# A change to a kernel

A Trainium2 kernel in raw Bass. Each change is traced through the code before it is run; then its result is given, and at the end why.

## The inputs

From the reference program:

~~~python
kernel_name = 'mk_dlrm_tower_d1_rec_r8_0c36bf'
~~~

The reference program's inputs, by name, type and shape:

~~~text
dense_ctx: float32 [2048, 16]
ids: int32 [2048, 16]
tbl_0: float32 [12500, 16]
tbl_1: float32 [1250, 16]
tbl_2: float32 [1000, 16]
tbl_3: float32 [1250, 16]
tbl_4: float32 [12500, 16]
tbl_5: float32 [125000, 16]
tbl_6: float32 [125000, 16]
tbl_7: float32 [125000, 16]
tbl_8: float32 [1250, 16]
tbl_9: float32 [1000, 16]
tbl_10: float32 [12500, 16]
tbl_11: float32 [1000, 16]
tbl_12: float32 [1250, 16]
tbl_13: float32 [12500, 16]
tbl_14: float32 [1250, 16]
tbl_15: float32 [1250, 16]
r_x0: float32 [2048, 39, 16]
W_top1: float32 [272, 512]
b_top1: float32 [512]
W_top2: float32 [512, 256]
b_top2: float32 [256]
W_top3: float32 [256, 1]
L0_rec_w: float32 [16, 16, 16]
L0_rec_alpha: float32 [624, 16]
L0_rec_hv: float32 [16, 16, 1]
~~~

## The kernel

This version passes the check below. Parts that the changes do not touch are left out, as marked.

~~~python
from contextlib import ExitStack
import numpy as np
import concourse.bass as bass
from concourse import mybir
F32 = mybir.dt.float32
F32R = mybir.dt.float32r
F16 = mybir.dt.float16
BF16 = mybir.dt.bfloat16
I32 = mybir.dt.int32
ALU = mybir.AluOpType
ACT = mybir.ActivationFunctionType
AX_X = mybir.AxisListType.X
P = 128
VOCAB = [12500, 1250, 1000, 1250, 12500, 125000, 125000, 125000, 1250, 1000, 12500, 1000, 1250, 12500, 1250, 1250]
B, F, H, D, K = 2048, 39, 16, 16, 16
S = len(VOCAB)
E = S * D
# ... lines 18 to 38 stand in the diff
MC = J // 2
NC = MC + 1
EXW = MC * P + P
XLP = (NC + 1) // 2
N1, N2 = 512, 256
DC = 16
def first_value(f):
    return BLOCK * f // REP
def spread_runs():
    runs = []
    for lo, hi in ((0, FM), (FM, F)):
        for odd in (0, 1):
            fs = list(range(lo + odd, hi, 2))
            while fs:
                n = 1
                while n < len(fs) and first_value(fs[n]) == first_value(fs[0]) + 13 * n:
                    n += 1
                n -= n > 1 and first_value(fs[n - 1]) + J > E
                width = min(J, E - first_value(fs[0]))
                runs.append((fs[0], n, first_value(fs[0]), width))
# ... lines 59 to 85 stand in the diff
    e = np.arange(F * BLOCK).reshape(F, D, D)
    first = np.array([first_value(f) for f in range(F)])[:, None, None, None]
    slot = (e[:, :, None, :] // REP) == first + np.arange(J)[None, None, :, None]
    slot_mask = np.zeros((F8 * 8, D, P), np.float32)
    slot_mask[0:F] = slot.reshape(F, D, P)
    slot_mask = slot_mask.reshape(F8, P, P).transpose(1, 0, 2).reshape(P, F8 * P)
# ... lines 92 to 100 stand in the diff
            return ctx.enter_context(nc.sbuf_tensor(name, shape, dt))
        def sem(name):
            return ctx.enter_context(nc.semaphore(name))
        ident = sb("ident", [P, P])
        warm = sb("warm", [P, 2])
        ids_sb = sb("ids_sb", [P, TILES, S], I32)
        e_all = sb("e_all", [P, TILES * E])
        spread = sb("spread", [P, 2, TPG, EXW])
        x0_main = sb("x0_main", [P, 2, HP, GB])
        x0_last = sb("x0_last", [P, 2, HP, GB])
        prod = sb("prod", [P, NC, HP, GB])
        coef = sb("coef", [P, NC, HP, 2 * K])
        z_sb = sb("z_sb", [P, 2, 2, GB])
        h1_sb = sb("h1_sb", [P, N1 // P, GB])
        h2_sb = sb("h2_sb", [P, N2 // P, GB])
        y_sb = sb("y_sb", [P, GROUPS, GB // 4])
        dense_sb = sb("dense_sb", [P, B], F32R)
        w1z_sb = sb("w1z_sb", [P, 2, N1])
        w1d_sb = sb("w1d_sb", [P, N1], F32R)
# ... lines 120 to 129 stand in the diff
        bsum_sb = sb("bsum_sb", [P, F + 1, K])
        arena = prod[:, :, :, :].rearrange("p c h b -> p (c h b)")
# ... lines 132 to 155 stand in the diff
        h1_ps = bank[4:6]
# ... lines 157 to 166 stand in the diff
        coef_in = sem("coef_in")
        table_in = sem("table_in")
        mlp_in = sem("mlp_in")
        pads_done = sem("pads_done")
        dense_in = sem("dense_in")
        dense_high = sem("dense_high")
        dense_low = sem("dense_low")
# ... lines 174 to 181 stand in the diff
        bsum_copied = sem("bsum_copied")
        wblock_done = sem("wblock_done")
        blast_done = sem("blast_done")
        c_done = sem("c_done")
        coef_done = sem("coef_done")
# ... lines 187 to 192 stand in the diff
        spread_ready = sem("spread_ready")
        transposed = sem("transposed")
# ... lines 195 to 206 stand in the diff
        y_ready = sem("y_ready")
        stored = sem("stored")
        PREP_LOADS, MLP_LOADS, X0_LOADS, DENSE_LOADS = 2, 4, 3, 12
# ... lines 210 to 216 stand in the diff
            sp.dma_start(w_hv_sb[:, :], w_hv.unsqueeze(0).broadcast_to([J, D, K * H + K])).then_inc(coef_in, 16)
            for q in range(4):
                rows = slice(32 * q, 32 * q + 32)
                for a in range(2):
                    sp.dma_start(dense_f[a][rows, :], dense_t[:, a * HALF:(a + 1) * HALF]).then_inc(dense_in, 16)
                sp.dma_start(w1d_f[rows, :], w1d).then_inc(dense_in, 16)
            def load_x0(g, p):
                if g >= 2:
                    sp.wait_ge(product_ready, NC * (g - 1))
                for j in range(2):
                    sp.dma_start(x0_main[64 * j:64 * j + 2 * FM, p, :, :], x0_m[g]).then_inc(x0_in[p], 16)
                sp.dma_start(x0_last[:, p, :, :], x0_l[g].unsqueeze(1).broadcast_to(
                    [2 * 8, J, HP * GB])).then_inc(x0_in[p], 16)
            load_x0(0, 0)
            load_x0(1, 1)
            sp.dma_start(w1z_sb[:, :, :], w1z.rearrange("(a p) n -> p a n", p=P)).then_inc(mlp_in, 16)
            sp.dma_start(w2_sb[:, :, :], w2.rearrange("(a p) n -> p a n", p=P)).then_inc(mlp_in, 16)
            sp.dma_start(w3_sb[:, :], w3).then_inc(mlp_in, 16)
            for g in range(2, GROUPS):
                load_x0(g, g % 2)
            sp.wait_ge(y_ready, GROUPS)
            sp.dma_start(y.rearrange("(g q b) a -> q g (b a)", g=GROUPS, q=4), y_sb[0:97:32, :, :]).then_inc(stored, 16)
            sp.wait_ge(stored, 16)
        @block.gpsimd
        def _(pool):
            pool.dma_start(ids_sb[:, :, :], ids).then_inc(ids_in, 16)
# ... lines 243 to 247 left out
            for g in range(GROUPS):
                if g >= 2:
                    pool.wait_ge(gathered[g % 2], gathered_by(g - 2))
                for t in range(g * TPG, (g + 1) * TPG):
                    for s in GATHERED:
                        pool.indirect_dma_start(
                            out=e_all[:, t * E + s * D:t * E + (s + 1) * D], out_offset=None,
                            in_=tables[s], in_offset=bass.IndirectOffsetOnAxis(ap=ids_sb[:, t, s:s + 1], axis=0),
# ... lines 256 to 274 stand in the diff
            def spread_weights():
                act.wait_ge(wh_done, 1)
                act.wait_ge(masks_in, 16)
                for j in range(J):
                    last = act.activation(wblock[:, :, j, :], wh_sb[:, :, :], ACT.Copy, scale=block_sb[:, j:j + 1])
                last.then_inc(wblock_done, 1)
            def spread_sums():
                act.wait_ge(bsum_done, 1)
                act.activation(bsum_sb[:, FM:FM + 8, :], b_ps[1][:, 0:8 * K].rearrange("p (f k) -> p f k", k=K),
                               ACT.Copy).then_inc(bsum_copied, 1)
                act.activation(bsum_sb[:, 0:FM, :], b_ps[0][:, :].rearrange("p (f k) -> p f k", k=K),
                               ACT.Copy).then_inc(bsum_copied, 1)
                act.wait_ge(bsum_copied, 1)
                for j in range(J):
                    last = act.activation(
                        blast[:, :, :, :, j],
                        bsum_sb[:, FM:FM + 8, :].rearrange("p f k -> p k f").unsqueeze(2).broadcast_to([P, K, 2, 8]),
                        ACT.Copy, scale=block_sb[:, j:j + 1])
                last.then_inc(blast_done, 1)
            def copy_coef():
                act.wait_ge(c_done, 1)
                for h in range(2):
                    act.activation(coef[:, 0:MC, :, h * K:(h + 1) * K].rearrange("p c a k -> p (c a) k"),
                                   c_ps[:, :].rearrange("p (k c) -> p c k", k=K), ACT.Copy, scale=half_sb[:, h:h + 1])
                    last = act.activation(coef[:, MC, :, h * K:(h + 1) * K],
# ... lines 300 to 320 stand in the diff
                        src = window(g, i0, count, width)
                        if f0 < FM:
                            dst = spread[:, p, :, 0:MC * P].rearrange("p t (j h f) -> p t j h f", j=J, h=2)[
                                :, :, 0:width, odd, f0:f0 + 2 * count - 1:2]
                        else:
                            dst = spread[:, p, :, MC * P:EXW].rearrange("p t (h f j) -> p t h f j", h=2, f=8)[
                                :, :, odd, f0 - FM:f0 - FM + 2 * count - 1:2, 0:width].rearrange("p t f j -> p t j f")
                        last = act.activation(dst, src, ACT.Copy)
                last.then_inc(spread_ready, 1)
            def window(g, i0, count, width):
                first = e_all[:, g * TPG * E + i0:g * TPG * E + i0 + 1]
# ... lines 332 to 357 stand in the diff
            copy_coef()
            for g in range(GROUPS):
                p = g % 2
                for c in range(NC):
# ... lines 362 to 369 stand in the diff
                    relu2(g - 1)
                    copy_y(g - 1)
                copy_z(g, p)
            for i in range(2):
                relu1(GROUPS - 1, i)
            relu2(GROUPS - 1)
            copy_y(GROUPS - 1)
        @block.vector
        def _(dve):
            dve.memset(warm[:, 0:1], 0.0).then_inc(warm_ready, 1)
            def split_dense():
                dve.wait_ge(dense_high, 3)
                for a in range(2):
                    cols = slice(a * HALF, (a + 1) * HALF)
                    dve.tensor_tensor(dense_sb[64:P, cols], dense_f[a][64:P, :], dense_sb[64:P, cols],
                                      ALU.subtract).then_inc(dense_low, 1)
                for q in (32, 96):
                    dve.tensor_tensor(w1d_sb[q:q + 32, :], w1d_f[q:q + 32, :], w1d_sb[q:q + 32, :],
                                      ALU.subtract).then_inc(dense_low, 1)
# ... lines 389 to 404 stand in the diff
                                  block_sb.unsqueeze(1).unsqueeze(3).broadcast_to([P, F8, 8, K]),
                                  ALU.mult).then_inc(alpha_spread, 1)
            def multiply_weights():
# ... lines 408 to 464 stand in the diff
                for c in range(NC):
# ... lines 466 to 488 stand in the diff
                pe.wait_ge(prep_in, 16 * PREP_LOADS)
                pe.wait_ge(alpha_spread, 1)
                for c in range(F8):
                    last = pe.matmul(b_ps[c // 4][:, c % 4 * P:(c % 4 + 1) * P], mask_sb[:, c * P:(c + 1) * P],
                                     alpha_block[:, c, :, :].rearrange("p f k -> p (f k)"), start=True, stop=True)
                last.then_inc(bsum_done, 1)
            def make_coef(k):
                if k == 0:
                    pe.wait_ge(bsum_copied, 2)
                    pe.wait_ge(wblock_done, 1)
                    pe.wait_ge(blast_done, 1)
                for j in range(2):
                    for odd in range(2):
                        row = 64 * j + 32 * odd
                        pe.matmul(c_ps[row:row + FM, k * MC * HP:(k + 1) * MC * HP], bsum_sb[:, 0:FM, k],
                                  wblock[:, k, j::2, odd::2], start=True, stop=True)
                last = pe.matmul(c4_ps[:, k * H:(k + 1) * H], blast[:, k, :, :, :].rearrange("p h f j -> p (h f j)"),
# ... lines 506 to 535 stand in the diff
                    pe.wait_ge(spread_ready, g + 1)
                if i == 2:
                    pe.wait_ge(product_ready, NC * g + 2)
                elif g > 0:
                    pe.wait_ge(product_ready, NC * (g - 1) + (MC, NC)[i])
                for c in range(2 * i, min(2 * i + 2, NC)):
                    for t in range(TPG):
                        col = c % 2 * GB + t * P
                        last = pe.transpose(value_bank(g, i)[:, col:col + P],
                                            spread[:, p, t, c * P:(c + 1) * P], ident[:, :])
                last.then_inc(transposed, 1)
            def contract(g, p, c):
                pe.wait_ge(product_ready, NC * g + (c + 1))
                for a in range(2):
                    for q in range(4):
                        last = pe.matmul(z_ps[p][32 * q:32 * q + 32, a * GB:(a + 1) * GB], coef[:, c, 4 * a + q, :],
# ... lines 552 to 565 stand in the diff
                    pe.matmul(out[a], w1d_sb[:, cols[a]], dense_sb[:, m * GB:(m + 1) * GB], start=(a == 0), stop=False,
# ... lines 567 to 626 stand in the diff
            transpose_values(0, 0)
            transpose_values(0, 1)
            pe.wait_ge(coef_done, 1)
# ... lines 630 to 635 stand in the diff
                    for i in range(2):
                        if g > 0 and c == LAYER1_AT[i]:
# ... lines 638 to 645 stand in the diff
                    layer3(g - 1)
            m, p = GROUPS - 1, (GROUPS - 1) % 2
            layer1(m, p, 0)
            layer1(m, p, 1)
            layer2(m)
            layer3(m)
def kernel(dense_ctx, ids, r_x0, W_top1, b_top1, W_top2, b_top2, W_top3, L0_rec_w, L0_rec_alpha, L0_rec_hv, **tables):
    import numpy as _np
    import concourse.bacc as _bacc
    from concourse import mybir as _mybir
    from concourse.bass_utils import run_bass_kernel_spmd as _run
    flat = lambda a: _np.ascontiguousarray(_np.asarray(a))
    ids, w1, hv = flat(ids), flat(W_top1), flat(L0_rec_hv)
    slot_mask, masks = shape_constants()
# ... lines 660 to 670 stand in the diff
        "small_tables": rows_to(small, P),
        "dense_t": rows_to(_np.concatenate([flat(dense_ctx).T, _np.ones((1, B), _np.float32)], 0), 32),
        "alpha": _np.concatenate([flat(L0_rec_alpha), _np.zeros(((8 * F8 - F) * S, K), _np.float32)], 0),
        "w_hv": _np.concatenate([flat(L0_rec_w).transpose(2, 0, 1).reshape(D, K * H), hv[:, :, 0].T], 1),
        "w1z": flat(w1[:K * H].reshape(K, H, N1).transpose(1, 0, 2).reshape(K * H, N1)),
        "w1d": rows_to(_np.concatenate([w1[K * H:], flat(b_top1)[None]], 0), 32),
        "w2": flat(W_top2),
        "b2": flat(flat(b_top2).reshape(2, P).T),
        "w3": flat(flat(W_top3).reshape(2, P).T),
        "slot_mask": slot_mask,
# ... lines 681 to 683 left out
    aps = {n: nc.dram_tensor(n, a.shape, _mybir.dt.from_np(a.dtype), kind="ExternalInput").ap() for n, a in arrays.items()}
    table_aps = {s: aps.pop(f"tbl_{s}") for s in GATHERED}
    y = nc.dram_tensor("y", (B, 1), _mybir.dt.float32, kind="ExternalOutput").ap()
    dlrm_tower(nc, tables=table_aps, y=y, **aps)
    return _run(nc, [arrays], core_ids=[0]).results[0]["y"]
~~~

## The check

Each version is built for the chip and then run in the instruction-level simulator with its race detector on. The run must end, and the outputs must be finite and agree with the reference within bounds. A version can fail by a data race, a semaphore race, a deadlock, NaN or inf, wrong values, a read of memory that it has not written, or a refusal by the build. The simulator fills memory that was never written with NaN and refuses most reads of bytes that still belong to an earlier tile.

## Change 1, to the kernel above

~~~diff
--- before.py
+++ after.py
@@ -18,21 +18,23 @@
 REP = F
 BLOCK = S * D
 J = 8
-ONE_HOT = [2, 9, 11, 1, 3, 8, 12]
+ONE_HOT = [2, 9, 11, 1, 3, 8, 12, 14, 15]
 GATHERED = [s for s in range(S) if s not in ONE_HOT]
 RC = 125
-CHUNKS = [VOCAB[s] // RC for s in ONE_HOT]
-CHUNK0 = [sum(CHUNKS[:n]) for n in range(len(ONE_HOT))]
-NCHUNK = sum(CHUNKS)
+ROWS = 2 * RC
+DIGITS = [VOCAB[s] // ROWS for s in ONE_HOT]
+DMAX = max(DIGITS)
+NSMALL = len(ONE_HOT)
+COLS = [2 * q * D for q in DIGITS]
+COL0 = [sum(COLS[:n]) for n in range(NSMALL)]
+W = sum(COLS)
 PARTS = 3
 TILES = B // P
 HALF = B // 2
-HT = HALF // P
 GB = 256
 TPG = GB // P
-SLOTS = 8
 GROUPS = B // GB
-STAGES = 3
+QT = TILES // 4
 HP = H // 2
 F8 = -(-F // 8)
 FM = 32
@@ -59,27 +61,15 @@
                 fs = fs[n:]
     return runs
 RUNS = spread_runs()
-NSMALL = len(ONE_HOT)
-LOOKUPS = [(n, c) for n in range(NSMALL) for c in range(CHUNKS[n])]
-FIRST_TABLES = CHUNK0[3]
-SPLIT_AT, MULTIPLY_AT, SUM_AT = 3, 3, 7
-COEF_AT, COEF_EVERY = 26, 2
-DENSE_AT = 45
-TAKE_AT = 5
-WEIGHTS_AFTER, SUMS_AFTER = 3, 5
-LATE_FIRST = 22
-LATE_STEPS = 12
+FIRST_COLS = COL0[3]
+SUM_AT, COEF_FROM, DENSE_AFTER = 1, 3, 4
+UNITS_AT = (2, 1, 1, 2, 1, 1, 1)
 LAYER1_AT, LAYER2_AT = (0, 1), 2
-Z_LOW_AT, H1_LOW_AT = 1, (2, 3)
-SPLIT_FROM = GROUPS
-ROUND_AT = 2
-def late_lookups(step):
-    if step < 0:
-        return range(LATE_FIRST)
-    if step >= LATE_STEPS:
+def units_at(step):
+    first, at = NSMALL * (step // (2 * NC) + 1), step % (2 * NC)
+    if first >= 4 * NSMALL or at >= len(UNITS_AT):
         return range(0)
-    return range(LATE_FIRST + (NCHUNK - LATE_FIRST) * step // LATE_STEPS,
-                 LATE_FIRST + (NCHUNK - LATE_FIRST) * (step + 1) // LATE_STEPS)
+    return range(first + sum(UNITS_AT[:at]), first + sum(UNITS_AT[:at + 1]))
 def gathered_by(g):
     return 16 * TPG * len(GATHERED) * (g // 2 + 1)
 def shape_constants():
@@ -92,9 +82,10 @@
     slot_block = (np.arange(P)[:, None] // D == np.arange(J)[None]).astype(np.float32)
     rows = np.arange(P)
     half = np.stack([rows // FM % 2 == 0, rows // FM % 2 == 1, rows // 64 == 0, rows // 64 == 1], 1)
-    table_row = np.concatenate([np.arange(P)[:, None] * c + np.arange(c) for c in CHUNKS], 1)
-    return slot_mask, np.concatenate([slot_block, half, table_row], 1).astype(np.float32)
-def dlrm_tower(nc, ids, ids_t, small_tables, tables, x0_m, x0_l, dense_t, alpha, w_hv, w1z, w1d, w2, b2, w3,
+    low_digit = np.arange(P)[:, None] + RC * np.arange(2)
+    high_digit = np.broadcast_to(np.arange(DMAX), (P, DMAX))
+    return slot_mask, np.concatenate([slot_block, half, low_digit, high_digit], 1).astype(np.float32)
+def dlrm_tower(nc, ids, ids_d, small_tables, tables, x0_m, x0_l, dense_t, alpha, w_hv, w1z, w1d, w2, b2, w3,
                slot_mask, masks, y):
     with ExitStack() as ctx:
         def sb(name, shape, dt=F32):
@@ -120,10 +111,16 @@
         w2_sb = sb("w2_sb", [P, N1 // P, N2])
         b2_sb = sb("b2_sb", [P, N2 // P])
         w3_sb = sb("w3_sb", [P, N2 // P])
-        masks_sb = sb("masks_sb", [P, J + 4 + NCHUNK])
-        block_sb, half_sb, row_sb = masks_sb[:, 0:J], masks_sb[:, J:J + 4], masks_sb[0:RC, J + 4:J + 4 + NCHUNK]
-        parts = sb("parts", [RC, NCHUNK, PARTS, D], BF16)
-        onehot = sb("onehot", [RC, SLOTS, HALF], BF16)
+        masks_sb = sb("masks_sb", [P, J + 6 + DMAX])
+        block_sb, half_sb = masks_sb[:, 0:J], masks_sb[:, J:J + 4]
+        low_sb, high_sb = masks_sb[0:RC, J + 4:J + 6], masks_sb[:, J + 6:J + 6 + DMAX]
+        parts = sb("parts", [RC, PARTS, W], BF16)
+        onehot = sb("onehot", [RC, NSMALL, 2, HALF], BF16)
+        low16 = sb("low16", [P, NSMALL * TILES], F16)
+        low_h = sb("low_h", [P, NSMALL, HALF], F16)
+        pick = sb("pick", [P, NSMALL * TILES, DMAX])
+        picked = sb("picked", [P, 2, QT * DMAX * D])
+        low_dram = nc.dram_tensor("low_dram", [NSMALL, B], F16, kind="Internal").ap()
         alpha_sb = sb("alpha_sb", [P, F8, K])
         w_hv_sb = sb("w_hv_sb", [P, K * H + K])
         wh_sb = sb("wh_sb", [P, K, H])
@@ -132,24 +129,21 @@
         at = [0]
         def early(n):
             at[0] += n
-            assert at[0] <= NC * HP * GB
+            assert at[0] <= 3 * HP * GB
             return arena[:, at[0] - n:at[0]]
+        wblock = prod[:, 3, :, :].rearrange("p h (j b) -> p (h j) b", b=H)
+        wblock = wblock.rearrange("p (k j) h -> p k j h", k=K)
+        blast = prod[:, 4, :, :].rearrange("p h (f j) -> p (h f) j", j=J)
+        blast = blast.rearrange("p (k h f) j -> p k h f j", k=K, h=2)
         mask_sb = early(F8 * P)
         alpha_block = early(F8 * 8 * K).rearrange("p (c f k) -> p c f k", c=F8, f=8)
-        wblock = early(K * J * H).rearrange("p (k j h) -> p k j h", k=K, j=J)
-        blast = early(K * 2 * 8 * J).rearrange("p (k h f j) -> p k h f j", k=K, h=2, j=J)
-        table_sb = early(NCHUNK * D).rearrange("p (c d) -> p c d", d=D)
-        rest_sb = early((NCHUNK - FIRST_TABLES) * D)[0:RC, :].rearrange("p (c d) -> p c d", d=D)
-        ids_i = early(STAGES * HALF).bitcast(I32).rearrange("p (a b) -> p a b", a=STAGES)
+        table_sb = early(W)
+        rest_sb = early(W)[0:RC, :]
+        ids_i = early(2 * NSMALL * TILES).bitcast(I32).rearrange("p (a c) -> p a c", a=2)
+        ids_f = early(2 * NSMALL * TILES).rearrange("p (a c) -> p a c", a=2)
+        high = early(4 * NSMALL * TILES).rearrange("p (i a c) -> p i a c", i=2, a=2)
         dense_f = [spread[:, a, :, :].rearrange("p t c -> p (t c)")[:, 0:HALF] for a in range(2)]
         w1d_f = z_sb[:, 0, :, :].rearrange("p a b -> p (a b)")
-        with nc.sbuf_tensor("ids_h", [RC, NSMALL, B], F16) as ids_h:
-            pass
-        splits = sb("splits", [P, NSMALL * B // 2], F32R)
-        w1z_parts = splits[:, 0:4 * N1].rearrange("p (i a n) -> p i a n", i=2, a=2)
-        w2_parts = splits[:, 4 * N1:8 * N1].rearrange("p (i a n) -> p i a n", i=2, a=N1 // P)
-        z_high, z_low = [splits[:, n * N1:(n + 1) * N1].rearrange("p (a b) -> p a b", a=2) for n in (8, 9)]
-        h1_high, h1_low = [splits[:, n * N1:(n + 2) * N1].rearrange("p (a b) -> p a b", a=N1 // P) for n in (10, 12)]
         bank = [ctx.enter_context(nc.psum_tensor(f"bank{i}", [P, 512], F32)) for i in range(8)]
         z_ps = bank[0:2]
         t_ps = bank[2:4]
@@ -157,10 +151,7 @@
         look_ps = bank[6:8]
         def value_bank(g, i):
             return t_ps[(XLP * g + i) % 2]
-        def h2_ps(m):
-            return h1_ps[1] if m < SPLIT_FROM else look_ps[0]
-        def y_ps(m):
-            return h1_ps[0] if m < SPLIT_FROM else look_ps[1]
+        h2_ps, y_ps = h1_ps[1], h1_ps[0]
         b_ps, c_ps, c4_ps = bank[0:2], bank[4], bank[5]
         prep_in = sem("prep_in")
         masks_in = sem("masks_in")
@@ -174,8 +165,12 @@
         warm_ready = sem("warm_ready")
         ident_done = sem("ident_done")
         ids_in = sem("ids_in")
-        staged = [sem(f"staged{i}") for i in range(STAGES)]
-        ids_ready = sem("ids_ready")
+        digits_in = sem("digits_in")
+        digit_step = sem("digit_step")
+        low_ready = sem("low_ready")
+        low_stored = sem("low_stored")
+        low_in = sem("low_in")
+        pick_ready = sem("pick_ready")
         wh_done = sem("wh_done")
         alpha_spread = sem("alpha_spread")
         bsum_done = sem("bsum_done")
@@ -187,6 +182,7 @@
         split_step = sem("split_step")
         onehot_ready = sem("onehot_ready")
         onehot_used = sem("onehot_used")
+        picked_out = sem("picked_out")
         looked_up = sem("looked_up")
         gathered = [sem(f"gathered{i}") for i in range(2)]
         x0_in = [sem(f"x0_in{i}") for i in range(2)]
@@ -195,12 +191,8 @@
         product_ready = sem("product_ready")
         contracted = sem("contracted")
         z_ready = sem("z_ready")
-        weights_high = sem("weights_high")
-        weights_low = sem("weights_low")
-        z_low_ready = sem("z_low_ready")
         h1_summed = sem("h1_summed")
         h1_ready = sem("h1_ready")
-        h1_low_ready = sem("h1_low_ready")
         h2_summed = sem("h2_summed")
         h2_ready = sem("h2_ready")
         y_summed = sem("y_summed")
@@ -210,7 +202,8 @@
         block = ctx.enter_context(nc.Block())
         @block.sync
         def _(sp):
-            sp.dma_start(table_sb, small_tables.rearrange("p (c d) -> p c d", d=D)).then_inc(table_in, 16)
+            sp.dma_start(ids_i, ids_d).then_inc(digits_in, 16)
+            sp.dma_start(table_sb, small_tables).then_inc(table_in, 16)
             sp.dma_start(masks_sb[:, :], masks).then_inc(masks_in, 16)
             sp.dma_start(alpha_sb[:, :, :], alpha.rearrange("(c p) k -> p c k", p=P)).then_inc(prep_in, 16)
             sp.dma_start(mask_sb, slot_mask).then_inc(prep_in, 16)
@@ -256,19 +249,9 @@
                         ).then_inc(gathered[g % 2], 16)
         @block.scalar
         def _(act):
-            def stage_ids(i):
-                n, a = i % NSMALL, i // NSMALL
-                act.dma_start(ids_i[:, i % STAGES, :], ids_t[n:n + 1, a * HALF:(a + 1) * HALF].broadcast_to(
-                    [P, HALF])).then_inc(staged[i % STAGES], 16)
-            def cast_ids(i):
-                n, a = i % NSMALL, i // NSMALL
-                act.wait_ge(staged[i % STAGES], 16 * (i // STAGES + 1))
-                act.activation(ids_h[:, n, a * HALF:(a + 1) * HALF], ids_i[0:RC, i % STAGES, :], ACT.Copy).then_inc(ids_ready, 1)
-                if i + STAGES < 2 * NSMALL:
-                    act.wait_ge(ids_ready, i + 1)
-                    stage_ids(i + STAGES)
-            for i in range(STAGES):
-                stage_ids(i)
+            def load_low(a, n, count):
+                act.dma_start(low_h[:, n:n + count, :], low_dram[n:n + count, a * HALF:(a + 1) * HALF].unsqueeze(0).broadcast_to(
+                    [P, count, HALF])).then_inc(low_in, 16)
             act.wait_ge(warm_ready, 1)
             act.activation(warm[:, 1:2], warm[:, 0:1], ACT.Copy)
             act.dma_start(b2_sb[:, :], b2).then_inc(mlp_in, 16)
@@ -300,21 +283,23 @@
                                           c4_ps[:, 0:K * H].rearrange("p (k a h) -> p h a k", k=K, h=2)[:, h],
                                           ACT.Copy, scale=half_sb[:, 2 + h:3 + h])
                 last.then_inc(coef_done, 1)
-            for i in range(NSMALL):
-                cast_ids(i)
-                if i == WEIGHTS_AFTER:
-                    spread_weights()
-                if i == SUMS_AFTER:
-                    spread_sums()
+            act.wait_ge(low_ready, 1)
+            act.dma_start(low_dram.rearrange("n b -> (n b)").rearrange("(p c) -> p c", p=P), low16[:, :]).then_inc(low_stored, 16)
+            act.wait_ge(low_stored, 16)
+            for n in range(0, NSMALL, 3):
+                load_low(0, n, 3)
+            spread_weights()
+            spread_sums()
             act.wait_ge(dense_in, 16 * DENSE_LOADS)
             for a in range(2):
                 act.activation(dense_sb[:, a * HALF:(a + 1) * HALF], dense_f[a], ACT.Copy).then_inc(dense_high, 1)
             act.activation(w1d_sb[:, :], w1d_f, ACT.Copy).then_inc(dense_high, 1)
-            for i in range(NSMALL, 2 * NSMALL):
-                cast_ids(i)
+            act.wait_ge(onehot_ready, 2 * NSMALL)
+            for n in range(0, NSMALL, 3):
+                load_low(1, n, 3)
             def spread_group(g, p):
                 act.wait_ge(gathered[p], gathered_by(g))
-                act.wait_ge(looked_up, NSMALL if g < GROUPS // 2 else 2 * NSMALL)
+                act.wait_ge(looked_up, NSMALL * (g // 2 + 1))
                 last = None
                 for f0, count, i0, width in RUNS:
                     for odd in range(2):
@@ -332,26 +317,20 @@
                 return bass.AP(first.tensor, first.offset, [list(first.ap[0]), [E, TPG], [1, width], [13, count]])
             def relu1(m, i):
                 act.wait_ge(h1_summed, 2 * m + (i + 1))
-                out = h1_sb[:, :, :] if m < SPLIT_FROM else h1_high
-                act.activation(out[:, 2 * i:2 * i + 2, :],
+                act.activation(h1_sb[:, 2 * i:2 * i + 2, :],
                                h1_ps[i][:, :].rearrange("p (a b) -> p a b", a=2), ACT.Relu).then_inc(h1_ready, 1)
             def relu2(m):
                 act.wait_ge(h2_summed, m + 1)
                 for a in range(2):
-                    act.activation(h2_sb[:, a, :], h2_ps(m)[:, a * GB:(a + 1) * GB], ACT.Relu,
+                    act.activation(h2_sb[:, a, :], h2_ps[:, a * GB:(a + 1) * GB], ACT.Relu,
                                    bias=b2_sb[:, a:a + 1]).then_inc(h2_ready, 1)
             def copy_y(m):
                 act.wait_ge(y_summed, m + 1)
-                act.activation(y_sb[:, m, :], y_ps(m)[:, 0:GB // 4], ACT.Copy).then_inc(y_ready, 1)
+                act.activation(y_sb[:, m, :], y_ps[:, 0:GB // 4], ACT.Copy).then_inc(y_ready, 1)
             def copy_z(g, p):
                 act.wait_ge(contracted, NC * (g + 1))
-                out = z_sb[:, p, :, :] if g < SPLIT_FROM else z_high
-                act.activation(out, z_ps[p][:, :].rearrange("p (a b) -> p a b", a=2),
+                act.activation(z_sb[:, p, :, :], z_ps[p][:, :].rearrange("p (a b) -> p a b", a=2),
                                ACT.Copy).then_inc(z_ready, 1)
-            def round_weights():
-                act.wait_ge(onehot_ready, 2 * NCHUNK)
-                act.activation(w1z_parts[:, 0, :, :], w1z_sb[:, :, :], ACT.Copy).then_inc(weights_high, 1)
-                act.activation(w2_parts[:, 0, :, :], w2_sb[:, :, :], ACT.Copy).then_inc(weights_high, 1)
             act.wait_ge(pads_done, 1)
             act.wait_ge(mlp_in, 16 * MLP_LOADS)
             spread_group(0, 0)
@@ -362,8 +341,6 @@
                     for i in range(2):
                         if g > 0 and c == LAYER1_AT[i]:
                             relu1(g - 1, i)
-                    if g == SPLIT_FROM and c == ROUND_AT:
-                        round_weights()
                 if g < GROUPS - 1:
                     spread_group(g + 1, 1 - p)
                 if g > 0:
@@ -389,16 +366,32 @@
                 dve.wait_ge(dense_low, 4)
                 pads = spread[:, :, :, MC * P:EXW].rearrange("p a t (h c) -> p (a t) h c", h=2)
                 dve.memset(pads[:, :, :, (F - FM) * J - 1:64], 0.0).then_inc(pads_done, 1)
-            def split_tables(part, chunks):
-                rows = table_sb[0:RC, chunks, :]
-                rest = rest_sb[:, 0:chunks.stop - chunks.start, :]
-                dve.tensor_copy(parts[:, chunks, 0, :], rows).then_inc(split_step, 1)
+            def find_digits():
+                dve.wait_ge(digits_in, 16)
+                dve.tensor_copy(ids_f, ids_i).then_inc(digit_step, 1)
+                dve.wait_ge(digit_step, 1)
+                dve.tensor_scalar(high[:, 1, :, :], ids_f, float(ROWS), None, ALU.is_ge).then_inc(digit_step, 1)
+                for q in range(2, DMAX):
+                    dve.wait_ge(digit_step, q)
+                    dve.scalar_tensor_tensor(high[:, q % 2, :, :], ids_f, float(ROWS * q), high[:, 1 - q % 2, :, :],
+                                             ALU.is_ge, ALU.add).then_inc(digit_step, 1)
+                dve.wait_ge(digit_step, DMAX)
+                dve.scalar_tensor_tensor(low16[:, :], high[:, 1 - DMAX % 2, 0, :], float(-ROWS), ids_f[:, 0, :], ALU.mult,
+                                         ALU.add).then_inc(low_ready, 1)
+            def make_pick():
+                dve.wait_ge(masks_in, 16)
+                dve.tensor_tensor(pick[:, :, :], high[:, 1 - DMAX % 2, 1, :].unsqueeze(2).broadcast_to([P, NSMALL * TILES, DMAX]),
+                                  high_sb.unsqueeze(1).broadcast_to([P, NSMALL * TILES, DMAX]),
+                                  ALU.is_equal).then_inc(pick_ready, 1)
+            def split_tables(part, cols):
+                rows, rest = table_sb[0:RC, cols], rest_sb[:, cols]
+                dve.tensor_copy(parts[:, 0, cols], rows).then_inc(split_step, 1)
                 dve.wait_ge(split_step, 4 * part + 1)
-                dve.tensor_tensor(rest, rows, parts[:, chunks, 0, :], ALU.subtract).then_inc(split_step, 1)
+                dve.tensor_tensor(rest, rows, parts[:, 0, cols], ALU.subtract).then_inc(split_step, 1)
                 dve.wait_ge(split_step, 4 * part + 2)
-                dve.tensor_copy(parts[:, chunks, 1, :], rest).then_inc(split_step, 1)
+                dve.tensor_copy(parts[:, 1, cols], rest).then_inc(split_step, 1)
                 dve.wait_ge(split_step, 4 * part + 3)
-                dve.tensor_tensor(parts[:, chunks, 2, :], rest, parts[:, chunks, 1, :], ALU.subtract).then_inc(split_step, 1)
+                dve.tensor_tensor(parts[:, 2, cols], rest, parts[:, 1, cols], ALU.subtract).then_inc(split_step, 1)
             def spread_alpha():
                 dve.wait_ge(prep_in, 16 * PREP_LOADS)
                 dve.tensor_tensor(alpha_block, alpha_sb[:, :, :].unsqueeze(2).broadcast_to([P, F8, 8, K]),
@@ -408,57 +401,50 @@
                 dve.wait_ge(coef_in, 16)
                 dve.tensor_tensor(wh_sb[:, :, :], w_hv_sb[:, 0:K * H].rearrange("p (k h) -> p k h", k=K),
                                   w_hv_sb[:, K * H:].unsqueeze(2).broadcast_to([P, K, H]), ALU.mult).then_inc(wh_done, 1)
-            def make_onehot(a, i):
-                n, c = LOOKUPS[i]
-                at = a * NCHUNK + i
-                if at >= SLOTS:
-                    dve.wait_ge(onehot_used, at - SLOTS + 1)
-                if c == 0:
-                    dve.wait_ge(ids_ready, a * NSMALL + n + 1)
-                dve.tensor_scalar(onehot[:, at % SLOTS, :], ids_h[:, n, a * HALF:(a + 1) * HALF],
-                                  row_sb[:, i:i + 1], None, ALU.is_equal).then_inc(onehot_ready, 1)
-            def take_rows(a, n):
-                dve.wait_ge(onehot_used, a * NCHUNK + CHUNK0[n] + CHUNKS[n])
-                s = ONE_HOT[n]
+            def make_onehot(i):
+                n, a = i % NSMALL, i // (2 * NSMALL)
+                dve.wait_ge(low_in, 16 * (3 * a + n // 3 + 1))
+                if a > 0:
+                    dve.wait_ge(onehot_used, i - NSMALL + 1)
+                for c in range(2):
+                    dve.tensor_scalar(onehot[:, n, c, :], low_h[0:RC, n, :], low_sb[:, c:c + 1], None,
+                                      ALU.is_equal).then_inc(onehot_ready, 1)
+            def pick_rows(i):
+                n, u = i % NSMALL, i // NSMALL
+                q, s = DIGITS[n], ONE_HOT[n]
+                dve.wait_ge(onehot_used, i + 1)
+                if i >= 2:
+                    dve.wait_ge(looked_up, i - 1)
+                found = picked[:, i % 2, 0:QT * q * D].rearrange("p (t q d) -> p t q d", t=QT, q=q)
+                at = n * TILES + u * QT
+                dve.tensor_tensor(found, look_ps[i % 2][:, 0:QT * q * D].rearrange("p (t q d) -> p t q d", t=QT, q=q),
+                                  pick[:, at:at + QT, 0:q].unsqueeze(3).broadcast_to([P, QT, q, D]),
+                                  ALU.mult).then_inc(picked_out, 1)
+                dve.wait_ge(picked_out, i + 1)
                 dve.tensor_reduce(
-                    e_all[:, :].rearrange("p (t i) -> p t i", i=E)[:, a * HT:(a + 1) * HT, s * D:(s + 1) * D],
-                    look_ps[(a * NSMALL + n) % 2][:, 0:HT * PARTS * D].rearrange("p (t c d) -> p t d c", t=HT, c=PARTS),
-                    AX_X, ALU.add).then_inc(looked_up, 1)
-            def lookup_step(a, i):
-                make_onehot(a, i)
-                n, c = LOOKUPS[i]
-                if n > 0 and c == TAKE_AT:
-                    take_rows(a, n - 1)
-            def split_weights(i):
-                dve.wait_ge(weights_high, i + 1)
-                parts_of, weights = ((w1z_parts, w1z_sb), (w2_parts, w2_sb))[i]
-                dve.tensor_tensor(parts_of[:, 1, :, :], weights[:, :, :], parts_of[:, 0, :, :],
-                                  ALU.subtract).then_inc(weights_low, 1)
-            def make_z_low(m, p):
-                dve.wait_ge(z_ready, m + 1)
-                dve.tensor_tensor(z_low, z_ps[p][:, :].rearrange("p (a b) -> p a b", a=2), z_high,
-                                  ALU.subtract).then_inc(z_low_ready, 1)
-            def make_h1_low(m, i):
-                dve.wait_ge(h1_ready, 2 * m + (i + 1))
-                dve.scalar_tensor_tensor(h1_low[:, 2 * i:2 * i + 2, :], h1_ps[i][:, :].rearrange("p (a b) -> p a b", a=2), 0.0,
-                                         h1_high[:, 2 * i:2 * i + 2, :], ALU.max, ALU.subtract).then_inc(h1_low_ready, 1)
+                    e_all[:, :].rearrange("p (t i) -> p t i", i=E)[:, u * QT:(u + 1) * QT, s * D:(s + 1) * D],
+                    found.rearrange("p t q d -> p t d q"), AX_X, ALU.add).then_inc(looked_up, 1)
+            find_digits()
+            make_pick()
+            spread_alpha()
             dve.wait_ge(table_in, 16)
-            split_tables(0, slice(0, FIRST_TABLES))
-            dve.wait_ge(masks_in, 16)
-            for i in range(NCHUNK):
-                lookup_step(0, i)
-                if i == SPLIT_AT:
-                    dve.wait_ge(split_step, 4)
-                    split_tables(1, slice(FIRST_TABLES, NCHUNK))
-                if i == SUM_AT:
-                    spread_alpha()
-                if i == MULTIPLY_AT:
-                    multiply_weights()
-                if i == DENSE_AT:
+            split_tables(0, slice(0, FIRST_COLS))
+            dve.wait_ge(split_step, 4)
+            multiply_weights()
+            make_onehot(0)
+            split_tables(1, slice(FIRST_COLS, W))
+            dve.wait_ge(pick_ready, 1)
+            dve.wait_ge(low_ready, 1)
+            for n in range(NSMALL):
+                if n < NSMALL - 1:
+                    make_onehot(n + 1)
+                pick_rows(n)
+                if n == DENSE_AFTER:
                     split_dense()
-            take_rows(0, NSMALL - 1)
-            for i in late_lookups(-1):
-                lookup_step(1, i)
+            for i in units_at(0):
+                if i // NSMALL % 2 == 0:
+                    make_onehot(i)
+            dve.wait_ge(bsum_done, 1)
             for g in range(GROUPS):
                 p = g % 2
                 dve.wait_ge(x0_in[p], 16 * X0_LOADS * (g // 2 + 1))
@@ -466,23 +452,17 @@
                     dve.wait_ge(transposed, XLP * g + (c // 2 + 1))
                     if g > 0:
                         dve.wait_ge(contracted, NC * (g - 1) + (c + 1))
+                    if g == 0 and c == 3:
+                        dve.wait_ge(c_done, 1)
                     x0 = x0_main if c < MC else x0_last
                     dve.tensor_tensor(prod[:, c, :, :], x0[:, p, :, :],
                                       value_bank(g, c // 2)[:, c % 2 * GB:(c % 2 + 1) * GB].unsqueeze(1).broadcast_to(
                                           [P, HP, GB]), ALU.mult).then_inc(product_ready, 1)
-                    if NC * g + c > 0:
-                        for i in late_lookups(NC * g + c - 1):
-                            lookup_step(1, i)
-                    if NC * g + c == LATE_STEPS:
-                        take_rows(1, NSMALL - 1)
-                    if g == SPLIT_FROM and c > ROUND_AT:
-                        split_weights(c - ROUND_AT - 1)
-                    if g > SPLIT_FROM and c == Z_LOW_AT:
-                        make_z_low(g - 1, 1 - p)
-                    for i in range(2):
-                        if g > SPLIT_FROM and c == H1_LOW_AT[i]:
-                            make_h1_low(g - 1, i)
-            m, p = GROUPS - 1, (GROUPS - 1) % 2
+                    for i in units_at(NC * g + c):
+                        pick_rows(i)
+                    for i in units_at(NC * g + c + 1):
+                        if i // NSMALL % 2 == 0:
+                            make_onehot(i)
         @block.tensor
         def _(pe):
             def sum_alpha():
@@ -506,30 +486,33 @@
                                  wh_sb[:, k, :], start=True, stop=True)
                 if k == K - 1:
                     last.then_inc(c_done, 1)
-            def look_up(a, i):
-                n, c = LOOKUPS[i]
-                at = a * NCHUNK + i
-                turn = a * NSMALL + n
-                if c == 0 and turn >= 2:
-                    pe.wait_ge(looked_up, turn - 1)
-                pe.wait_ge(onehot_ready, at + 1)
-                for t in range(HT):
-                    last = pe.matmul(look_ps[turn % 2][:, t * PARTS * D:(t + 1) * PARTS * D],
-                                     onehot[:, at % SLOTS, t * P:(t + 1) * P],
-                                     parts[:, i, :, :].rearrange("p c d -> p (c d)"),
-                                     start=(c == 0 and t == 0), stop=(c == CHUNKS[n] - 1), skip_group_check=True)
+            def look_up(i):
+                n, u = i % NSMALL, i // NSMALL
+                w = DIGITS[n] * D
+                if i >= 2:
+                    pe.wait_ge(picked_out, i - 1)
+                pe.wait_ge(onehot_ready, 2 * (u // 2 * NSMALL + n + 1))
+                for t in range(QT):
+                    at = (u % 2 * QT + t) * P
+                    for c in range(2):
+                        for part in range(PARTS):
+                            col = COL0[n] + c * w
+                            last = pe.matmul(look_ps[i % 2][:, t * w:(t + 1) * w], onehot[:, n, c, at:at + P],
+                                             parts[:, part, col:col + w], start=(t == 0 and c == 0 and part == 0),
+                                             stop=(c == 1 and part == PARTS - 1), skip_group_check=True)
                 last.then_inc(onehot_used, 1)
+            made = 0
+            sum_alpha()
             pe.wait_ge(split_step, 4)
-            made = 0
-            for i in range(NCHUNK):
-                if i == FIRST_TABLES:
+            for n in range(NSMALL):
+                if n == 3:
                     pe.wait_ge(split_step, 8)
-                look_up(0, i)
-                if i == SUM_AT:
-                    sum_alpha()
-                if i >= COEF_AT and (i - COEF_AT) % COEF_EVERY == 0 and made < K:
+                look_up(n)
+                if n >= COEF_FROM:
                     make_coef(made)
                     made += 1
+            for k in range(made, K):
+                make_coef(k)
             def transpose_values(g, i):
                 p = g % 2
                 if i == 0:
@@ -552,14 +535,9 @@
                                          prod[:, c, 4 * a + q, :], start=(c == 0 and a == 0), stop=(c == NC - 1),
                                          skip_group_check=True)
                 last.then_inc(contracted, 1)
-            def high_products(out, weights, k, cols, high, first):
-                pe.matmul(out, weights[:, 0, k, cols], high, start=first, stop=False, skip_group_check=True)
-                pe.matmul(out, weights[:, 1, k, cols], high, start=False, stop=False, skip_group_check=True)
             def layer1(m, p, i):
-                if 0 < m <= SPLIT_FROM and i == 0:
+                if m > 0 and i == 0:
                     pe.wait_ge(y_ready, m)
-                if m == SPLIT_FROM and i == 0:
-                    pe.wait_ge(weights_low, 2)
                 out = [h1_ps[i][:, a * GB:(a + 1) * GB] for a in range(2)]
                 cols = [slice((2 * i + a) * P, (2 * i + a + 1) * P) for a in range(2)]
                 for a in range(2):
@@ -567,60 +545,27 @@
                               skip_group_check=True)
                 if i == 0:
                     pe.wait_ge(z_ready, m + 1)
-                if m < SPLIT_FROM:
-                    for a in range(2):
-                        for k in range(2):
-                            last = pe.matmul(out[a], w1z_sb[:, k, cols[a]], z_sb[:, p, k, :], start=False, stop=(k == 1),
-                                             skip_group_check=True)
-                else:
-                    for a in range(2):
-                        for k in range(2):
-                            high_products(out[a], w1z_parts, k, cols[a], z_high[:, k, :], False)
-                    if i == 0:
-                        pe.wait_ge(z_low_ready, m - SPLIT_FROM + 1)
-                    for a in range(2):
-                        for k in range(2):
-                            last = pe.matmul(out[a], w1z_parts[:, 0, k, cols[a]], z_low[:, k, :], start=False, stop=(k == 1),
-                                             skip_group_check=True)
+                for a in range(2):
+                    for k in range(2):
+                        last = pe.matmul(out[a], w1z_sb[:, k, cols[a]], z_sb[:, p, k, :], start=False, stop=(k == 1),
+                                         skip_group_check=True)
                 last.then_inc(h1_summed, 1)
             def layer2(m):
-                out = [h2_ps(m)[:, a * GB:(a + 1) * GB] for a in range(2)]
+                out = [h2_ps[:, a * GB:(a + 1) * GB] for a in range(2)]
                 cols = [slice(a * P, (a + 1) * P) for a in range(2)]
-                if m < SPLIT_FROM:
-                    pe.wait_ge(h1_ready, 2 * m + 2)
-                    for a in range(2):
-                        for c in range(N1 // P):
-                            last = pe.matmul(out[a], w2_sb[:, c, cols[a]], h1_sb[:, c, :], start=(c == 0),
-                                             stop=(c == N1 // P - 1))
-                else:
-                    if m == SPLIT_FROM:
-                        pe.wait_ge(looked_up, 2 * NSMALL)
+                pe.wait_ge(h1_ready, 2 * m + 2)
+                for a in range(2):
                     for c in range(N1 // P):
-                        if c % 2 == 0:
-                            pe.wait_ge(h1_ready, 2 * m + (c // 2 + 1))
-                        for a in range(2):
-                            high_products(out[a], w2_parts, c, cols[a], h1_high[:, c, :], c == 0 and a == 0)
-                    for c in range(N1 // P):
-                        if c % 2 == 0:
-                            pe.wait_ge(h1_low_ready, 2 * (m - SPLIT_FROM) + (c // 2 + 1))
-                        for a in range(2):
-                            last = pe.matmul(out[a], w2_parts[:, 0, c, cols[a]], h1_low[:, c, :], start=False,
-                                             stop=(c == N1 // P - 1), skip_group_check=True)
+                        last = pe.matmul(out[a], w2_sb[:, c, cols[a]], h1_sb[:, c, :], start=(c == 0),
+                                         stop=(c == N1 // P - 1))
                 last.then_inc(h2_summed, 1)
             def layer3(m):
                 pe.wait_ge(h2_ready, 2 * m + 2)
-                if m > SPLIT_FROM:
-                    pe.wait_ge(y_ready, m)
                 for a in range(2):
                     for q in range(4):
-                        last = pe.matmul(y_ps(m)[32 * q:32 * q + 1, 0:GB // 4], w3_sb[:, a:a + 1],
+                        last = pe.matmul(y_ps[32 * q:32 * q + 1, 0:GB // 4], w3_sb[:, a:a + 1],
                                          h2_sb[:, a, q * (GB // 4):(q + 1) * (GB // 4)], start=(a == 0), stop=(a == 1))
                 last.then_inc(y_summed, 1)
-            for i in late_lookups(-1):
-                look_up(1, i)
-                if made < K:
-                    make_coef(made)
-                    made += 1
             pe.wait_ge(ident_done, 2)
             pe.wait_ge(mlp_in, 16 * MLP_LOADS)
             pe.wait_ge(dense_low, 4)
@@ -630,6 +575,8 @@
             for g in range(GROUPS):
                 p = g % 2
                 for c in range(NC):
+                    for i in units_at(NC * g + c):
+                        look_up(i)
                     contract(g, p, c)
                     if c == 1:
                         transpose_values(g, 2)
@@ -638,8 +585,6 @@
                             layer1(g - 1, 1 - p, i)
                     if g > 0 and c == LAYER2_AT:
                         layer2(g - 1)
-                    for i in late_lookups(NC * g + c):
-                        look_up(1, i)
                     if g < GROUPS - 1 and c >= MC - 1:
                         transpose_values(g + 1, c - (MC - 1))
                 if g > 0:
@@ -660,11 +605,14 @@
     x0 = _np.zeros((B, FM + 8, H), _np.float32)
     x0[:, 0:F] = flat(r_x0)
     x0 = x0.reshape(GROUPS, GB, FM + 8, HP, 2).transpose(0, 4, 2, 3, 1)
-    small = _np.concatenate([flat(tables[f"tbl_{s}"]).reshape(RC, -1) for s in ONE_HOT], 1)
+    small = _np.concatenate([flat(tables[f"tbl_{s}"]).reshape(q, 2, RC, D).transpose(2, 1, 0, 3).reshape(RC, -1)
+                             for s, q in zip(ONE_HOT, DIGITS)], 1)
+    hot = ids[:, ONE_HOT]
     rows_to = lambda a, n: _np.concatenate([a, _np.zeros((n - a.shape[0],) + a.shape[1:], a.dtype)], 0)
     arrays = {
         "ids": flat(ids.reshape(TILES, P, S).transpose(1, 0, 2)),
-        "ids_t": flat(ids[:, ONE_HOT].T),
+        "ids_d": flat(_np.stack([flat(hot.T).reshape(P, NSMALL * TILES),
+                                 hot.reshape(TILES, P, NSMALL).transpose(1, 2, 0).reshape(P, NSMALL * TILES)], 1)),
         **{f"tbl_{s}": flat(tables[f"tbl_{s}"]) for s in GATHERED},
         "x0_m": flat(x0[:, :, 0:FM]).reshape(GROUPS, 2 * FM, HP * GB),
         "x0_l": flat(x0[:, :, FM:FM + 8]).reshape(GROUPS, 2 * 8, HP * GB),
~~~

### Trace

1. The diff in order.
- Constants: `ONE_HOT` gains 14 and 15. Two-digit lookup constants appear, and `SPLIT_FROM` goes.
- `units_at` replaces `late_lookups`.
- The `masks` input changes layout.
- SBUF: new `parts`, `onehot`, `low16`, `low_h`, `pick`, `picked` and the DRAM tensor `low_dram`. `wblock`/`blast` move to `prod` chunks 3 and 4, and `splits`/`ids_h` go.
- PSUM: `h2_ps`, `y_ps` become fixed banks 5 and 4.
- Semaphores: `digits_in`, `digit_step`, `low_ready`, `low_stored`, `low_in`, `pick_ready`, `picked_out` are added. `staged`, `ids_ready` and the weight-split ones go.
- SP loads `ids_d`. ACT stores and reloads the low digits. DVE finds digits, makes one-hots, picks. PE `look_up` is per quarter. Host arrays `small` and `ids_d` change.

2. Sizes. `DIGITS` = 4,4,4,5,5,5,5,5,5; DMAX 5; NSMALL 9; COLS 128×3, 160×6; W = 1344; FIRST_COLS 384. `QT` = 4, so a lookup covers at most 4·80 = 320 fp32, inside one bank. `masks` has 8+4+2+5 = 19 columns, equal to `J + 6 + DMAX`.

3. Arena. 640+640+1344+1344+288+288+576 = 5120, under the assertion's 3·8·256 = 6144. `wblock` has 16·8·16 = 2048 elements, exactly chunk 3; `blast` has 16·2·8·8 = 2048, exactly chunk 4. Both reshapes divide evenly.

4. SBUF total in bytes, in order: ident 512, warm 8, ids_sb 1024, e_all 16384, spread 10240, x0 pair 32768, prod 40960, coef 5120, z 4096, h1 4096, h2 2048, y 2048, dense 8192, w1z 4096, w1d 2048, w2 4096, b2 8, w3 8, masks 76, parts 8064, onehot 36864, low16 288, low_h 18432, pick 2880, picked 2560, alpha 320, w_hv 1088, wh 1024, bsum 2560. The sum is 211908. The Trainium skill's SBUF page gives about 208 KiB usable, 212992. About 1 KiB remains, so small padding fits; the margin is thin but positive.

5. Digits. `tensor_copy` brings `digit_step` to 1, the first `is_ge` to 2. q=2 waits 2 and writes high[0] from high[1]; q=3 waits 3 and writes high[1]; q=4 waits 4 and writes high[0], giving 5. The last operation waits `DMAX` = 5 and reads index 1−1 = 0, the right buffer. `low16` = id − 250·high is 0..249, exact in F16. Layout: linear index 144p+c equals n·B+b on both host and `low_dram`.

6. Table layout. `reshape(q, 2, RC, D).transpose(2, 1, 0, 3)` gives columns c·w + q·16 + d, matching `col = COL0[n] + c * w`. `low_digit` is r + 125c, which agrees. `pick` uses n·16+t from `transpose(1, 2, 0)`, matching `at = n * TILES + u * QT`. Values come out right if data arrive in order.

7. `low_dram` round trip. ACT waits `low_ready` 1, stores, waits `low_stored` 16, then loads. The store is the only user of its semaphore, so its 16 means landed. Ordered.

8. Are the reloads ordered with their readers? ACT runs `for n in range(0, NSMALL, 3): load_low(0, n, 3)`, issuing three DMAs for n = 0, 3, 6 with no wait between them, each `.then_inc(low_in, 16)`. DVE in `make_onehot` waits `low_in` at `16 * (3 * a + n // 3 + 1)`: for n=0 that is 16, for n=3 it is 32, for n=6 it is 48. With all three in flight the maximum is 48. The value 16 can be composed of, say, 10 increments from the first DMA, 4 from the second and 2 from the third. The Trainium skill's DMA page states that completion is not FIFO per issuing engine, and that two in-flight DMAs sharing a semaphore let such a wait pass before the earlier one has landed. Only the wait for 48 is sound.

9. Does another wait close it? Before `make_onehot(0)` DVE waits on `table_in`, `split_step` and `coef_in`, none related to these loads. ACT itself never waits on `low_in`. So `low_h[0:RC, 0, :]` may be read while its DMA is still writing. For a=1 the targets are 64 and 80 of 96, with the same three loads in flight after `onehot_ready` 18: the same fault again.

10. Does the shape of other shared semaphores differ? `mlp_in`, `prep_in`, `dense_in` and `x0_in[p]` are waited at full totals of what is issued, and `gathered` is split by parity with a pool wait before reuse. So those show no partial target; `low_in` alone does.

11. Remaining places: deadlock. PE does `sum_alpha`, which needs `alpha_spread`, made before DVE's table wait. `look_up(0)` needs `onehot_ready` 2. `make_coef(0)` after `look_up(3)` needs ACT's `spread_weights`/`spread_sums`, which need `wh_done` and `bsum_done`, both already reachable. `split_dense` at n=4 needs `dense_high`, on ACT next. No cycle.

12. Main loop. Step 0 has units 9,10; steps 1 to 6 carry 11, 12, 13–14, 15, 16, 17. `look_up(9)` waits `picked_out` 8, and unit 10 waits 9, both met before the loop. `look_up(11)` waits 10, met by `pick_rows(9)`. Unit 18 at step 10 needs `onehot_ready` 20; `make_onehot(18)` runs after product 9 and waits `onehot_used` 10. The last, unit 35, falls at step 26; step 30 gives `first` = 36 and an empty range. `spread_group(g)` needs 9·(g//2+1), and quarter u covers groups 2u, 2u+1.

13. Overlays. Products 0..2 overwrite mask and alpha after `bsum_done`; digits and `pick` sources after `pick_ready` and `low_ready`; split sources after `onehot_used` for n ≥ 3, which implies `split_step` 8. Chunks 3 and 4 follow `c_done` 1, set by the last coefficient matmul, and MATMULs complete in program order. `picked` reuse waits `looked_up` i−1; look banks wait `picked_out` i−1. These hold.

14. Weighing. The build looks able to accept the kernel, numbers and counts agree, and no wait cycle appears. The fault is `low_in`: waits for 16, 32, 64 and 80 can be met by increments of different in-flight DMAs. The race detector is expected to report it at the first `make_onehot`, as a semaphore race, with the data race on `low_h` its consequence. The tight SBUF total is a lesser risk.

Verdict before the run: it fails with a semaphore race (chance of passing: 12 in 100).

### Result

The version failed with a semaphore race.

~~~text
SemaphoreRace: DVE (I-768) waits for semaphore $116 low_in >= 16, which can be met by Activation (I-465) (incremented it to 16) and also by Activation (I-467) (incremented it to 48): on hardware the wait may pass after either.
~~~

## Trying a fix

Step 8 found it. `low_in` is semaphore $116: the wait for 16 in `make_onehot` accepts increments of either named ACT load, I-465 (to 16) or I-467 (to 48). Each of the three slots in `low_h` needs its own count; the second half has the same slip.

~~~diff
--- before.py
+++ after.py
@@ -170,5 +170,5 @@
         low_ready = sem("low_ready")
         low_stored = sem("low_stored")
-        low_in = sem("low_in")
+        low_in = [sem(f"low_in{i}") for i in range(NSMALL // 3)]
         pick_ready = sem("pick_ready")
         wh_done = sem("wh_done")
@@ -252,5 +252,5 @@
             def load_low(a, n, count):
                 act.dma_start(low_h[:, n:n + count, :], low_dram[n:n + count, a * HALF:(a + 1) * HALF].unsqueeze(0).broadcast_to(
-                    [P, count, HALF])).then_inc(low_in, 16)
+                    [P, count, HALF])).then_inc(low_in[n // 3], 16)
             act.wait_ge(warm_ready, 1)
             act.activation(warm[:, 1:2], warm[:, 0:1], ACT.Copy)
@@ -404,5 +404,5 @@
             def make_onehot(i):
                 n, a = i % NSMALL, i // (2 * NSMALL)
-                dve.wait_ge(low_in, 16 * (3 * a + n // 3 + 1))
+                dve.wait_ge(low_in[n // 3], 16 * (a + 1))
                 if a > 0:
                     dve.wait_ge(onehot_used, i - NSMALL + 1)
~~~

Each semaphore now receives one load per half. The wait for 16 covers the only load then in flight on it; the second is issued after `onehot_ready` 18, hence after that wait, and 32 is the full total. SBUF use stays the same and two semaphores are added. The waits stay reachable, so no new deadlock is expected. The remaining risk is a fault in the new lookup or the overlays on `prod` that the first message hid. Chance of passing: 83 in 100.

The patched version passed the check.

The pass confirms that separate semaphores remove the reported race and that no second fault stops the check; the patched version was not run on a chip. The patch cures the fault: each wait now counts every load that can have been issued on its semaphore before the wait passes. Three loads still overlap, so nothing is given up but two more semaphores. The printed code shows no other place to mend.

## Why change 1 failed

The rule is on the Trainium skill's DMA page: engines finish independently, so two DMAs in flight need separate semaphores or a wait for their full total. Before the change `staged[i % STAGES]` gave each load in flight its own semaphore, and `cast_ids` called `stage_ids` for the same semaphore only after its own wait on it. The results could be wrong on a chip: the page records stale partitions read under this pattern, and wrong low digits give wrong one-hots.

The trace in hindsight. The forecast was right. Steps 8 and 9 decided it and hold in their conclusion. Step 9's list of earlier DVE waits is incomplete: `digits_in`, `masks_in`, `prep_in` and `digit_step` also precede `make_onehot(0)`, but none of them follows a `low_h` load. The recount agrees with W = 1344, the arena's 5120 of 6144 and the 9 units that `units_at` places in steps 0 to 6 of each of the first three tens. That the build produced a program settles the thin SBUF margin of step 4. The pass of the patched version, which changes only `low_in`, settles for the checker the doubts on deadlock, overlays and values in steps 11 to 13.

To carry over. When a change lets several DMAs in flight share one semaphore, list every wait target against the total that can have been issued before the wait passes. A target below that total can be met by the wrong DMA's increments, even when all were issued from one queue in order, unless the DMAs that it does not count are issued only after the increments that it counts have arrived.
